# A change to a kernel

A Trainium2 kernel in raw Bass. Each change is traced through the code before it is run; then its result is given, and at the end why.

## The inputs

From the reference program:

~~~python
kernel_name = 'mk_prb_d2_jaxref_r8_58c9eb'
~~~

The reference program's inputs, by name, type and shape:

~~~text
L0_attn_hidden_states: float32 [2, 1024, 128]
L0_attn_q_w: float32 [768, 128]
L0_attn_k_w: float32 [768, 128]
L0_attn_v_w: float32 [192, 128]
L0_attn_a_w: float32 [6, 128]
L0_attn_b_w: float32 [6, 128]
L0_attn_g_w: float32 [192, 128]
L0_attn_o_w: float32 [128, 192]
L0_attn_conv_q_w: float32 [768, 4]
L0_attn_conv_k_w: float32 [768, 4]
L0_attn_conv_v_w: float32 [192, 4]
L0_attn_A_log: float32 [6]
L0_attn_dt_bias: float32 [6]
L0_attn_norm_weight: float32 [192]
L0_ffn_Wqkv: float32 [6, 128, 3072]
L0_ffn_q_scale: float32 [6, 64]
L0_ffn_k_scale: float32 [6, 64]
L0_ffn_Wo: float32 [6, 1024, 128]
L0_ffn_ln_g: float32 [6, 128]
L0_ffn_ln_b: float32 [6, 128]
L0_ffn_W1: float32 [6, 128, 682]
L0_ffn_b1: float32 [6, 682]
L0_ffn_W2: float32 [6, 341, 128]
L0_ffn_b2: float32 [6, 128]
L1_attn_Wq: float32 [128, 128]
L1_attn_bq: float32 [128]
L1_attn_Wk: float32 [128, 128]
L1_attn_bk: float32 [128]
L1_attn_Wv: float32 [128, 128]
L1_attn_bv: float32 [128]
L1_attn_Wo: float32 [128, 128]
L1_attn_bo: float32 [128]
L1_ffn_col_emb: float32 [16, 128]
L1_ffn_gate_w1: float32 [128, 64]
L1_ffn_gate_b1: float32 [64]
L1_ffn_gate_w2: float32 [64, 16]
L1_ffn_gate_b2: float32 [16]
L1_ffn_W_cols: float32 [16, 128, 32]
L1_ffn_b_cols: float32 [16, 32]
L1_ffn_proj_w: float32 [512, 128]
L1_ffn_proj_b: float32 [128]
L1_ffn_ln_g: float32 [128]
L1_ffn_ln_b: float32 [128]
~~~

## The kernel

This version passes the check below. Parts that the changes do not touch are left out, as marked.

~~~python
from contextlib import ExitStack
import numpy as np
import concourse.bass as bass
from concourse import mybir
F32 = mybir.dt.float32
BF16 = mybir.dt.bfloat16
I32 = mybir.dt.int32
ALU = mybir.AluOpType
ACT = mybir.ActivationFunctionType
AX = mybir.AxisListType.X
P = 128
BATCH, SEQ, D = 2, 1024, 128
NT = BATCH * SEQ // P
TB = SEQ // P
NEG = -1e30
EXP_MAX = 87.0
def buffers(nc, ctx):
    taken = []
    def sb(name, shape, dt=F32):
        return ctx.enter_context(nc.sbuf_tensor(name, shape, dt))
    def ps(name, shape, dt=F32):
        return ctx.enter_context(nc.psum_tensor(name, shape, dt))
    def sem(name):
        taken.append(nc.alloc_semaphore(name))
        return taken[-1]
    def clear():
        if taken:
            nc.clear_and_free_semaphores(taken)
            nc.all_engine_barrier()
# ... lines 30 to 44 left out
        last = eng.tensor_tensor(y, tmp, y, ALU.mult)
# ... lines 46 to 48 left out
def normalise(nc, x, xn, xnT, ident, tag):
    GT = 4
    with ExitStack() as ctx:
        sb, ps, sem = buffers(nc, ctx)
# ... lines 53 to 57 left out
        st_rdy, mv_rdy, rs_rdy, centred, xn_rdy, tp_done, xnT_rdy, tick = (sem(f"{tag}_{s}") for s in (
            "st_rdy", "mv_rdy", "rs_rdy", "centred", "xn_rdy", "tp_done", "xnT_rdy", "tick"))
# ... lines 60 to 98 left out
        sb, ps, sem = buffers(nc, ctx)
        qT = sb("qT", [P, GH, BATCH * SEQ])
        kT = sb("kT", [P, GH, BATCH * SEQ])
# ... lines 102 to 109 left out
            xnT = first.enter_context(nc.sbuf_tensor("xnT", [P, BATCH, KCONV - 1 + SEQ], F32))
# ... lines 111 to 120 left out
GH, HK, HV, KCONV = 6, 128, 32, 4
KD, VD = GH * HK, GH * HV
VB = [(0, 128), (128, VD - 128)]
# ... lines 124 to 131 left out
        sb, ps, sem = buffers(nc, ctx)
# ... lines 133 to 155 left out
        w_ld = sem("d_w_ld")
        init = sem("d_init")
        unit_rdy = sem("d_unit_rdy")
        proj_done = sem("d_proj_done")
# ... lines 160 to 175 left out
        tick = {e: sem(f"d_tick_{e}") for e in ("pe", "act", "dve", "pool")}
# ... lines 177 to 345 left out
        sb, ps, sem = buffers(nc, ctx)
# ... lines 347 to 350 left out
        def each(name, shape, dt=F32):
# ... lines 352 to 366 left out
        knT, inv, invT, out = kt_in, kt_in, gt, bv
# ... lines 368 to 385 left out
        init = sem("c_init")
        tile_in, turned, kn_rdy, m1_rdy, kb_rdy, kdec_rdy = (sems(x) for x in
            ("tile_in", "turned", "kn_rdy", "m1_rdy", "kb_rdy", "kdec_rdy"))
# ... lines 389 to 392 left out
        u_done, u_rdy, w_done, t_rdy, tt_done, tt_rdy, ttf_rdy = (sems(x) for x in
            ("u_done", "u_rdy", "w_done", "t_rdy", "tt_done", "tt_rdy", "ttf_rdy"))
        po_done, rhs_step, d_done, d_rdy, od_done, s_step, s_rdy, o_step, out_rdy = (sems(x) for x in
            ("po_done", "rhs_step", "d_done", "d_rdy", "od_done", "s_step", "s_rdy", "o_step", "out_rdy"))
        tick = {e: sem(f"c_tick_{e}") for e in ("pe", "act", "dve", "pool")}
# ... lines 398 to 643 left out
        sb, ps, sem = buffers(nc, ctx)
        nw = sb("o_nw", [P, VD])
        wo = sb("o_wo", [P, len(VB), D])
# ... lines 647 to 650 left out
        on = [sb(f"o_on{i}", [P, VD]) for i in range(2)]
        oT = [sb(f"o_oT{i}", [P, len(VB), P]) for i in range(2)]
        tp = [ps(f"o_tp{i}", [P, 512]) for i in range(2)]
        yp = [ps(f"o_yp{i}", [P, 512]) for i in range(2)]
        x_ld, w_ld, ms_rdy, rs_rdy, on_rdy, tp_done, oT_rdy, y_done, x_rdy, tick = (sem("o_" + s) for s in (
            "x_ld", "w_ld", "ms_rdy", "rs_rdy", "on_rdy", "tp_done", "oT_rdy", "y_done", "x_rdy", "tick"))
# ... lines 657 to 720 left out
    wo = np.zeros((len(VB) * P, D), np.float32)
# ... lines 722 to 724 left out
DEPTH, HEADS, DH, WIN = 6, 16, 64, 32
INNER = HEADS * DH
DFF = int(D * 4 * 2 / 3)
HP = HEADS // 2
NWIN = P // WIN
FB = [(0, 128), (128, 128), (256, DFF - 256)]
C_QKV, C_V, C_WO = 0, 2 * INNER, 3 * INNER
# ... lines 732 to 737 left out
WPARTS = [(0, 1300), (1300, 2600), (2600, 3900), (3900, NWC)]
TILES = DEPTH * NT
GT = 4
GROUPS = TILES // GT
FIRST_SLOT, LAST_SLOT = -3, TILES + 5
RN = 2 * HEADS + GT
NEWTON = 11
# ... lines 745 to 750 left out
def local_layers(nc, x, h0, ident, identb, dram):
    with ExitStack() as ctx:
        sb, ps, sem = buffers(nc, ctx)
        H = sb("l_H", [P, BATCH, SEQ + 1])
# ... lines 755 to 757 left out
        maskb = sb("l_maskb", [P, 2, 2 * WIN], BF16)
# ... lines 759 to 766 left out
        qT = [sb(f"l_qT{i}", [P, HP, P]) for i in range(2)]
        kT = sb("l_kT", [P, HP, WIN + 2 * P])
# ... lines 769 to 774 left out
        pT = sb("l_pT", [P, HP, P])
        oT = sb("l_oT", [P, HP, P])
        xt = sb("l_xt", [P, GT, D])
        st = sb("l_st", [P, GT, 6])
        mv = sb("l_mv", [P, GT, 2])
        shift = sb("l_shift", [P, GT])
        xn = sb("l_xn", [P, GT, D])
        xnT = sb("l_xnT", [P, 512])
# ... lines 783 to 786 left out
        A = [ps(f"l_A{i}", [P, 512]) for i in range(2)]
        S = ps("l_S", [P, HEADS, 2 * WIN])
        T = [ps(f"l_T{i}", [P, 512]) for i in range(2)]
        O = [ps(f"l_O{i}", [P, 512]) for i in range(2)]
        const_ld = sem("l_const_ld")
        w_ld = [sem(f"l_w_ld{i}") for i in range(2)]
        tab_ld = [sem(f"l_tab_ld{i}") for i in range(2)]
        init = sem("l_init")
# ... lines 795 to 799 left out
        s_done, mx_rdy, sd_rdy, e_rdy, rs_sum, rs_rdy, p_rdy = (sem("l_" + s) for s in (
            "s_done", "mx_rdy", "sd_rdy", "e_rdy", "rs_sum", "rs_rdy", "p_rdy"))
        v_done, v_rdy, vw_rdy = (sem("l_" + s) for s in ("v_done", "v_rdy", "vw_rdy"))
        pT_done, pT_rdy, pv_done, oT_rdy, y_done, h_rdy = (sem("l_" + s) for s in (
            "pT_done", "pT_rdy", "pv_done", "oT_rdy", "y_done", "h_rdy"))
        x_done, x_rdy, st_rdy, mv_rdy, var_rdy, xn_rdy, xnT_done, xnT_rdy = (sem("l_" + s) for s in (
            "x_done", "x_rdy", "st_rdy", "mv_rdy", "var_rdy", "xn_rdy", "xnT_done", "xnT_rdy"))
# ... lines 807 to 813 left out
        def cols(m, n=P):
            t = m % NT
            return H[:, t // TB, P * (t % TB):P * (t % TB) + n]
# ... lines 817 to 821 left out
        def has(m):
            return 0 <= m < TILES
        @block.sync
        def _(sp):
            def weights(layer, part):
                c0, c1 = WPARTS[part]
                sp.dma_start(wts[layer % 2][:, c0:c1], dram["l_wts"][layer, :, c0:c1]).then_inc(w_ld[layer % 2], 16)
# ... lines 829 to 869 left out
        def _(pe):
# ... lines 871 to 899 left out
            def scores(m, pairs):
                p = m % 2
                if pairs[0] == 0:
                    pe.wait_ge(qkT_rdy, 4 * m + 4)
                    if p == 0:
                        pe.wait_ge(kc_rdy, m // 2 + 1)
                for pair in pairs:
                    for wd in range(NWIN):
                        for e in range(2):
                            r = slice(DH * e, DH * e + DH)
                            last = pe.matmul(S[WIN * wd:WIN * wd + WIN, HP * e + pair, :],
                                             qT[p][r, pair, WIN * wd:WIN * wd + WIN],
                                             kT[r, pair, P * p + WIN * wd:P * p + WIN * wd + 2 * WIN],
                                             start=False, stop=True, skip_group_check=True)
                if pairs[-1] == HP - 1:
                    last.then_inc(s_done, 1)
# ... lines 916 to 925 left out
            def values(m):
                p, n = m % 2, m + 1
                pe.wait_ge(pT_rdy, 2 * m + 2)
                pe.wait_ge(vw_rdy, VW_TOTAL[m])
                pe.wait_ge(v_rdy, 2 * min(n, TILES - 1) + 2)
                if n == TILES:
                    pe.wait_ge(oT_rdy, 2 * m)
                if group_at(n, 1) is not None:
                    pe.wait_ge(x_rdy, group_at(n, 1) + 1)
                if group_at(n, 2) is not None:
                    pe.wait_ge(xnT_rdy, group_at(n, 2) + 1)
                if group_at(n, 3) is not None:
                    pe.wait_ge(gl_rdy, 3 * group_at(n, 3) + 3)
                    pe.wait_ge(u_rdy, 3 * group_at(n, 3) + 1)
                if group_at(n, 4) is not None:
                    pe.wait_ge(f_rdy, group_at(n, 4) + 1)
                if group_at(n, 5) is not None and group_at(n, 5) >= GROUPS - 4:
                    pe.wait_ge(back_rdy, group_at(n, 5) - (GROUPS - 4) + 1)
                for i in range(4):
                    for wd in range(NWIN):
                        for bank in range(2):
                            for e in range(2):
                                pair, half = 4 * bank + i, e ^ bank
                                r = slice(DH * e, DH * e + DH)
                                if (wd, e) == (1, 0) or (wd, e) == (3, 1):
                                    keys = vn[p][r, e, DH * pair:DH * pair + DH]
                                else:
                                    keys = vw[p][r, wd, DH * pair:DH * pair + DH]
                                last = pe.matmul(O[bank][DH * half:DH * half + DH, P * i + WIN * wd:P * i + WIN * wd + WIN], keys,
                                                 pT[r, pair, WIN * wd:WIN * wd + WIN], start=True, stop=True,
                                                 skip_group_check=True)
                last.then_inc(pv_done, 1)
# ... lines 958 to 1021 left out
            for g in range(4):
                for i in range(GT):
                    last = pe.transpose(banks[g][:, P * i:P * i + P], h0[:, GT * g + i, :], ident[:])
# ... lines 1025 to 1083 left out
        def _(act):
# ... lines 1085 to 1104 left out
            def keep_qkT(m, c):
# ... lines 1106 to 1108 left out
                if c < 2:
                    if m >= 2:
                        act.wait_ge(s_done, m - 1)
                    dst = qT[p][:, 4 * c:4 * c + 4, :]
                else:
                    if m >= 1:
                        act.wait_ge(s_done, m)
                    dst = kT[:, 4 * (c - 2):4 * (c - 2) + 4, WIN + P * p:WIN + P * p + P]
# ... lines 1117 to 1134 left out
            def normed(n, k):
                act.wait_ge(shift_rdy, k + 1)
                act.wait_ge(xnT_done, k)
                for i in range(GT):
                    c = 2 * HEADS + i
                    last = act.activation(xn[:, i, :], xt[:, i, :], ACT.Identity, scale=rn[n % 2][:, c:c + 1], bias=shift[:, i:i + 1])
                last.then_inc(xn_rdy, 1)
            def gelu(k, i):
# ... lines 1143 to 1145 left out
                act.activation(gl[0:cn, i, :], O[i % 2][0:cn, :], ACT.Gelu,
                               bias=wts[(k // 4) % 2][0:cn, C_B1 + i:C_B1 + i + 1]).then_inc(gl_rdy, 1)
# ... lines 1148 to 1192 left out
        def _(dve):
# ... lines 1194 to 1230 left out
            def inverse_roots(n, m):
                low, y, t, base = ss[m % 2][:], rn[m % 2][:], rn_t[:], NEWTON * m
# ... lines 1233 to 1269 left out
            def lone_roots(k):
                low, y, t, base = ss[0][:, 2 * HEADS:], rn[0][:, 2 * HEADS:], rn_t[:, 2 * HEADS:], NEWTON * TILES + NEWTON * (k - GROUPS + 2)
# ... lines 1272 to 1312 left out
            def result(k):
                g = k % 4
                part = x[:, GT * g:GT * g + GT, :].rearrange("p a d -> p (a d)")
# ... lines 1316 to 1322 left out
            for b in range(BATCH):
                last = dve.memset(H[DH:P, b, 0:1], 0.0)
# ... lines 1325 to 1370 left out
        def _(pool):
# ... lines 1372 to 1374 left out
            def scale(m):
# ... lines 1376 to 1385 left out
            def keys_before(m):
                if m >= 2:
                    pool.wait_ge(s_done, m - 1)
                if m % TB == 0:
                    pool.memset(kT[:, :, 0:WIN], 0.0).then_inc(kc_rdy, 1)
                else:
                    pool.wait_ge(qkT_rdy, 4 * m)
                    pool.tensor_copy(kT[:, :, 0:WIN], kT[:, :, 2 * P:2 * P + WIN]).then_inc(kc_rdy, 1)
            def probs(m):
# ... lines 1395 to 1397 left out
                pool.tensor_tensor(pn[:].rearrange("p a e k -> p e a k"), sd[m % 2][:].rearrange("p (e a) k -> p e a k", e=2),
                                   rs[:].rearrange("p (e a o) -> p e a o", e=2, o=1).to_broadcast([P, 2, HP, 2 * WIN]),
                                   ALU.mult).then_inc(p_rdy, 1)
            def table(layer, a):
                pool.wait_ge(tab_ld[layer % 2], 32 * (layer // 2 + 1))
                pool.tensor_tensor(tab[layer % 2][:, a, :, :], tab[layer % 2][:, a, :, :],
                                   scales[layer % 2][:, a:a + 1, :].to_broadcast([P, TB, DH]), ALU.mult).then_inc(tab_rdy, 1)
# ... lines 1405 to 1422 left out
def local_layer_constants():
# ... lines 1424 to 1427 left out
    base = (half + np.float32(0.4 * DH)) / np.float32(1.4 * DH)
    power = (pos - SEQ // 2) / np.float32(WIN // 2)
    scale = np.concatenate([base[None, :] ** power[:, None]] * 2, -1).astype(np.float32)
    cos, sin = np.cos(freqs), np.sin(freqs)
    sign = np.where(np.arange(DH) < DH // 2, -1, 1).astype(np.float32)
    tabs = np.stack([cos * scale * 8.0, sin * sign * scale * 8.0, cos / scale, sin * sign / scale])
    tables = tabs.reshape(4, TB, P, DH).transpose(2, 0, 1, 3).astype(np.float32)
    i, j = np.arange(P)[:, None, None] % WIN, np.arange(2 * WIN)[None, None, :]
    out = (j < i) | (j > i + WIN)
    first = (np.arange(2)[None, :, None] == 1) & (np.arange(P)[:, None, None] < WIN) & (j < WIN)
    mask = np.where(out | first, np.float32(NEG), np.float32(0))
    return np.ascontiguousarray(tables), np.ascontiguousarray(mask)
def pack_local_weights(Wqkv, q_scale, k_scale, Wo, ln_g, ln_b, W1, b1, W2, b2):
    wts = np.zeros((DEPTH, P, NWC), np.float32)
    wts[:, :, C_QKV:C_V] = Wqkv[:, :, 0:2 * INNER]
    wts[:, :, C_V:C_WO] = Wqkv[:, :, 2 * INNER:].reshape(DEPTH, P, HP, 2, DH).transpose(0, 1, 3, 2, 4).reshape(DEPTH, P, INNER)
    Wo = Wo.reshape(DEPTH, HP, 2, DH, D).copy()
    Wo[:, HP // 2:] = Wo[:, HP // 2:, ::-1]
    wts[:, :, C_WO:C_W1] = Wo.reshape(DEPTH, HP, P, D).transpose(0, 2, 1, 3).reshape(DEPTH, P, HP * D)
    wts[:, :, C_W1:C_W2] = W1
    for f, (c0, cn) in enumerate(FB):
        wts[:, 0:cn, C_W2 + D * f:C_W2 + D * f + D] = W2[:, c0:c0 + cn]
        wts[:, 0:cn, C_B1 + f] = b1[:, DFF + c0:DFF + c0 + cn]
        wts[:, 0:cn, C_B1 + 3 + f] = b1[:, c0:c0 + cn]
    wts[:, :, C_LN], wts[:, :, C_LN + 1], wts[:, :, C_B2] = ln_g, ln_b, b2
    swap = lambda s: np.concatenate([s[:, DH // 2:], s[:, :DH // 2]], 1)
    scales = np.concatenate([q_scale, swap(q_scale), k_scale, swap(k_scale)], 1)
# ... lines 1455 to 1705 stand in the diff
def column_mixture(nc, x, xn, xnT, ident, dram):
    with ExitStack() as ctx:
        sb, ps, sem = buffers(nc, ctx)
        w = sb("m_w", [P, CB * P])
        pw = sb("m_pw", [P, CB, D])
        gw1 = sb("m_gw1", [P, GATE_H])
        gw2 = sb("m_gw2", [GATE_H, NCOL])
        bcol = sb("m_bcol", [P, CB + 1])
        rows = sb("m_rows", [1, NCOL + D])
        lng = sb("m_lng", [P, 2, D])
        emb = sb("m_emb", [NCOL, D])
        spread = sb("m_spread", [NCOL, CB * P])
        order = sb("m_order", [P, NCOL])
        ones_row = sb("m_ones_row", [1, P])
# ... lines 1720 to 1737 left out
        (w_ld, emb_step, ess_rdy, ers_step, embT_done, embT_rdy, xss_rdy, xrs_step, g_done, g_rdy, sim_done, gat_done, step, act_step,
         wT_done, wT_rdy, sp_done, comb_rdy, y_done, y_rdy, st_rdy, mv_rdy, rs_step, out_step, init, tick, ptick) = (sem("m_" + s) for s in (
# ... lines 1740 to 1744 left out
        loads = ((w[:], "m_w"), (pw[:], "m_pw"), (gw1[:], "m_gw1"), (gw2[:], "m_gw2"), (bcol[:], "m_bcol"), (rows[:], "m_rows"),
                 (emb[:], "m_emb"), (spread[:], "m_spread"))
        wide = ((lng[:].rearrange("p a d -> p (a d)"), "m_lng", 2 * D), (order[:], "m_order", NCOL))
        LOADED = 16 * (len(loads) + len(wide))
# ... lines 1749 to 1752 left out
        def _(sp):
            for dst, name in loads:
                sp.dma_start(dst, dram[name]).then_inc(w_ld, 16)
            for dst, name, n in wide:
                sp.dma_start(dst, dram[name].broadcast_to([P, n])).then_inc(w_ld, 16)
        @block.tensor
        def _(pe):
            pe.wait_ge(w_ld, LOADED)
            pe.wait_ge(init, 1)
            for g in range(NG):
                for c in range(1 + CB):
# ... lines 1764 to 1767 left out
                    pe.matmul(gp[n % 4][0:m, :], lhs, xnT[:, 512 * g:512 * g + 512], start=True, stop=True).then_inc(g_done, 1)
            pe.wait_ge(ers_step, RSQRT_STEPS + 1)
            pe.transpose(yp[0][:, 0:NCOL], emb[:], ident[0:NCOL, 0:NCOL]).then_inc(embT_done, 1)
# ... lines 1771 to 1793 left out
            for g in range(NG):
# ... lines 1795 to 1797 left out
                for k in range(4):
# ... lines 1799 to 1801 left out
                    for c in range(CB):
                        mm = pe.matmul(yt, cT[:, c, P * t:P * t + P], pw[:, c, :], start=False, stop=(c == CB - 1),
                                       skip_group_check=True)
                mm.then_inc(y_done, 1)
        @block.scalar
        def _(act):
            act.wait_ge(w_ld, LOADED)
            for g in range(NG):
                for c in range(1 + CB):
                    n = g * (1 + CB) + c
                    act.wait_ge(g_done, n + 1)
                    if c == 0:
                        ins = act.activation(hT[:, 512 * g:512 * g + 512], gp[n % 4][0:GATE_H, :], ACT.Gelu,
                                             bias=bcol[0:GATE_H, CB:CB + 1])
                    else:
                        ins = act.activation(cT[:, c - 1, 512 * g:512 * g + 512], gp[n % 4][:], ACT.Gelu, bias=bcol[:, c - 1:c])
# ... lines 1818 to 1821 left out
            act.activation(sg[:], sg[:], ACT.Exp, scale=-1.0).then_inc(act_step, 1)
            act.wait_ge(step, MIX_EX)
            act.activation(ex[:], ex[:], ACT.Exp).then_inc(act_step, 1)
            for g in range(NG):
                act.wait_ge(wT_done, g + 1)
                act.activation(wT[:, 512 * g:512 * g + 512], gp[g][0:NCOL, :], ACT.Copy).then_inc(wT_rdy, 1)
        @block.vector
        def _(dve):
            dve.memset(ones_row[:], 1.0).then_inc(init, 1)
            dve.tensor_tensor(xsq[:], xn[:], xn[:], ALU.mult).then_inc(xss_rdy, 1)
            dve.wait_ge(w_ld, LOADED)
            dve.tensor_tensor(esq[:], emb[:], emb[:], ALU.mult).then_inc(emb_step, 1)
            dve.wait_ge(emb_step, 1)
            dve.tensor_reduce(ess[:], esq[:], AX, ALU.add).then_inc(ess_rdy, 1)
            dve.wait_ge(xss_rdy, 1)
            dve.tensor_reduce(xss[:], xsq[:], AX, ALU.add).then_inc(xss_rdy, 1)
# ... lines 1838 to 1840 left out
            def link(ins):
                nonlocal steps
                steps += 1
                ins.then_inc(step, 1)
# ... lines 1845 to 1867 left out
            for g in range(NG):
                for c in range(CB):
                    n = g * CB + c
                    dve.wait_ge(sp_done, n + 1)
                    part = cT[:, c, 512 * g:512 * g + 512]
                    dve.tensor_tensor(part, part, gp[n % 4][:], ALU.mult).then_inc(comb_rdy, 1)
            for g in range(NG):
                s = slice(4 * g, 4 * g + 4)
                dve.wait_ge(y_done, g + 1)
# ... lines 1877 to 1884 left out
            dve.tensor_tensor(y[:], y[:], mv[:, :, 0:1].to_broadcast([P, NT, D]), ALU.subtract).then_inc(out_step, 1)
# ... lines 1886 to 1889 left out
            dve.tensor_tensor(y[:], y[:], lng[:, 0:1, :].to_broadcast([P, NT, D]), ALU.mult).then_inc(out_step, 1)
            dve.tensor_tensor(x[:], x[:], lng[:, 1:2, :].to_broadcast([P, NT, D]), ALU.add).then_inc(out_step, 1)
# ... lines 1892 to 1904 left out
def pack_mixture_weights(W_cols, b_cols, gate_b1, gate_b2, proj_w, proj_b, ln_g, ln_b):
    w = np.ascontiguousarray(W_cols.transpose(1, 0, 2).reshape(D, NCOL * NNEU))
    pw = np.ascontiguousarray(proj_w.reshape(CB, P, D).transpose(1, 0, 2))
    bcol = np.zeros((P, CB + 1), np.float32)
    bcol[:, 0:CB] = b_cols.reshape(CB, P).T
    bcol[0:GATE_H, CB] = gate_b1
    return w, pw, bcol, np.concatenate([gate_b2, proj_b])[None], np.concatenate([ln_g, ln_b])[None]
def mixture_constants():
    spread = (np.arange(CB * P)[None, :] // NNEU == np.arange(NCOL)[:, None]).astype(np.float32)
    return spread, np.arange(NCOL, 0, -1, dtype=np.float32)[None]
def program(nc, dram):
    with ExitStack() as ctx:
        sb, ps, sem = buffers(nc, ctx)
        x = sb("x", [P, NT, D])
        xn = sb("xn", [P, NT, D])
        ident = sb("ident", [P, P])
        identb = sb("identb", [P, P], BF16)
        loaded, stored = sem("loaded"), sem("stored")
        with nc.Block() as block:
            @block.sync
            def _(sp):
                for dst, src in ((x[:], dram["x"].rearrange("(t p) d -> p t d", p=P)), (ident[:], dram["ident"]),
                                 (identb[:], dram["identb"])):
                    sp.dma_start(dst, src).then_inc(loaded, 16)
                sp.wait_ge(loaded, 48)
        gated_delta(nc, x, xn, ident, identb, dram)
        local_layers(nc, x, xn, ident, identb, dram)
# ... lines 1932 to 1938 stand in the diff
            def _(sp):
                sp.dma_start(dram["out"].rearrange("(t p) d -> p t d", p=P), x[:]).then_inc(stored, 16)
                sp.wait_ge(stored, 16)
def kernel(L0_attn_hidden_states, L0_attn_q_w, L0_attn_k_w, L0_attn_v_w, L0_attn_a_w, L0_attn_b_w, L0_attn_g_w, L0_attn_o_w,
           L0_attn_conv_q_w, L0_attn_conv_k_w, L0_attn_conv_v_w, L0_attn_A_log, L0_attn_dt_bias, L0_attn_norm_weight,
           L0_ffn_Wqkv, L0_ffn_q_scale, L0_ffn_k_scale, L0_ffn_Wo, L0_ffn_ln_g, L0_ffn_ln_b, L0_ffn_W1, L0_ffn_b1, L0_ffn_W2,
           L0_ffn_b2, L1_attn_Wq, L1_attn_bq, L1_attn_Wk, L1_attn_bk, L1_attn_Wv, L1_attn_bv, L1_attn_Wo, L1_attn_bo,
           L1_ffn_col_emb, L1_ffn_gate_w1, L1_ffn_gate_b1, L1_ffn_gate_w2, L1_ffn_gate_b2, L1_ffn_W_cols, L1_ffn_b_cols,
           L1_ffn_proj_w, L1_ffn_proj_b, L1_ffn_ln_g, L1_ffn_ln_b):
    import concourse.bacc as bacc
    from concourse.bass_utils import run_bass_kernel_spmd
    import ml_dtypes
    A = np.ascontiguousarray
    bf16 = ml_dtypes.bfloat16
    w_qkv, w_abg, w_conv, wo = pack_delta_weights(*[A(a) for a in (
        L0_attn_q_w, L0_attn_k_w, L0_attn_v_w, L0_attn_a_w, L0_attn_b_w, L0_attn_g_w, L0_attn_o_w,
        L0_attn_conv_q_w, L0_attn_conv_k_w, L0_attn_conv_v_w)])
    tri, causal, blocks = delta_constants()
    l_wts, l_scales = pack_local_weights(*[A(a) for a in (
# ... lines 1958 to 1965 stand in the diff
    arrays = {"x": A(L0_attn_hidden_states).reshape(-1, D), "ident": np.eye(P, dtype=np.float32), "identb": np.eye(P, dtype=bf16),
              "d_w_qkv": w_qkv, "d_w_abg": w_abg, "d_w_conv": w_conv, "d_wo": wo, "d_dt_bias": A(L0_attn_dt_bias)[None],
# ... lines 1968 to 1975 stand in the diff
    dram = {k: nc.dram_tensor("in_" + k, a.shape, mybir.dt.from_np(a.dtype), kind="ExternalInput").ap() for k, a in arrays.items()}
    dram["out"] = nc.dram_tensor("result", (BATCH * SEQ, D), F32, kind="ExternalOutput").ap()
    program(nc, dram)
    r = run_bass_kernel_spmd(nc, [{"in_" + k: a for k, a in arrays.items()}], core_ids=[0])
    return r.results[0]["result"].reshape(BATCH, SEQ, D)
~~~

## The check

Each version is built for the chip and then run in the instruction-level simulator with its race detector on. The run must end, and the outputs must be finite and agree with the reference within bounds. A version can fail by a data race, a semaphore race, a deadlock, NaN or inf, wrong values, a read of memory that it has not written, or a refusal by the build. The simulator fills memory that was never written with NaN and refuses most reads of bytes that still belong to an earlier tile.

## Change 1, to the kernel above

~~~diff
--- before.py
+++ after.py
@@ -1455,251 +1455,278 @@
     return wts, np.ascontiguousarray(scales)
 AH, AD = 16, D // 16
 SPAN = 3 * P
-APR = AH // 2
-VW = 32
-QUADS = AH * VW // P
-def windowed_attention(nc, x, xnT, ident, identb, dram):
+QUADS, GROUP = 4, 4
+VW, VS = 32, 16
+RING = 3
+def windowed_attention(nc, x, xnT, ident, dram):
     with ExitStack() as ctx:
         sb, ps, sem = buffers(nc, ctx)
-        w = sb("a_w", [P, 3, D])
-        wo = sb("a_wo", [P, QUADS, D])
-        bias = sb("a_bias", [P, 2])
-        bias_q = sb("a_bias_q", [P, 1])
-        row_b = sb("a_row_b", [1, 2, D])
-        ones_row = sb("a_ones_row", [1, P])
-        heads = sb("a_heads", [P, AH])
-        spread = sb("a_spread", [P, P])
-        maskb = sb("a_mask", [P, NT, 2, P], BF16)
-        qT = sb("a_qT", [P, NT * P])
-        kT = sb("a_kT", [P, P + NT * P + P])
-        v = sb("a_v", [P, NT + 2, AH, AD])
-        vwin = [sb(f"a_vwin{i}", [P, 3, AH, VW]) for i in range(2)]
-        qz = sb("a_qz", [P, AH, P])
-        negmax = sb("a_negmax", [P, APR, 2])
-        pr = [sb(f"a_pr{i}", [P, 2, SPAN]) for i in range(2)]
-        pT = [sb(f"a_pT{i}", [P, 2, SPAN]) for i in range(4)]
-        oT = sb("a_oT", [P, QUADS * P])
-        inv = sb("a_inv", [P, QUADS * P])
-        s_ps = [ps(f"a_s{i}", [P, 2, 512]) for i in range(2)]
-        t_ps = ps("a_t", [P, 2, 512])
+        w = sb("a_w", [P, 2 * QUADS + 1, D])
+        wo = sb("a_wo", [P, D])
+        bias = sb("a_bias", [P, 2 * QUADS])
+        bias_q = sb("a_bias_q", [P, QUADS])
+        row_b = sb("a_row_b", [P, 2, D])
+        mask = sb("a_mask", [P, SPAN])
+        qT = sb("a_qT", [P, QUADS, NT * P])
+        kT = sb("a_kT", [P, QUADS, NT * P])
+        v = sb("a_v", [P, NT, AH * VS + VS])
+        junk = [sb(f"a_junk{i}", [P, SPAN]) for i in range(2)]
+        negmax = [sb(f"a_negmax{i}", [P, QUADS, P]) for i in range(2)]
+        pT = [sb(f"a_pT{i}", [P, AH, SPAN]) for i in range(RING)]
+        oS = sb("a_oS", [P, 512])
+        inv = sb("a_inv", [P, AH])
+        on = sb("a_on", [P, D])
+        onT = sb("a_onT", [P, P])
+        s_ps = [ps(f"a_s{i}", [P, 512]) for i in range(GROUP)]
+        t_ps = [ps(f"a_t{i}", [P, 512]) for i in range(2)]
+        m_ps = ps("a_m", [P, 512])
         o_ps = ps("a_o", [P, 512])
-        y_ps = ps("a_y", [P, 512])
-        (w_ld, init, bq_rdy, proj_done, proj_rdy, v_rdy, vwin_rdy, qz_rdy, s_done, mx_rdy, p_rdy, t_done, t_rdy, pv_done,
-         oT_rdy, sum_done, inv_rdy, on_rdy, y_done, x_rdy) = (sem("a_" + s) for s in (
-            "w_ld init bq_rdy proj_done proj_rdy v_rdy vwin_rdy qz_rdy s_done mx_rdy p_rdy t_done t_rdy pv_done "
-            "oT_rdy sum_done inv_rdy on_rdy y_done x_rdy").split())
-        tick = {e: sem(f"a_tick_{e}") for e in ("pe", "act", "dve", "pool")}
+        (w_ld, init, bo_rdy, bq_rdy, proj_done, q_rdy, k_rdy, v_done, v_rdy, s_done, mx_rdy, nm_done, qa_rdy, t_done, p_rdy, sel_rdy,
+         pv_done, oS_rdy, ot_done, inv_rdy, on_rdy, onT_done, onT_rdy, y_done, x_rdy) = (sem("a_" + s) for s in (
+            "w_ld init bo_rdy bq_rdy proj_done q_rdy k_rdy v_done v_rdy s_done mx_rdy nm_done qa_rdy t_done p_rdy sel_rdy "
+            "pv_done oS_rdy ot_done inv_rdy on_rdy onT_done onT_rdy y_done x_rdy").split())
         NC = NT * P // 512
-        ACT_TURNS = (1, 4, 7)
-        loads = ((w, "a_w"), (wo, "a_wo"), (bias, "a_bias"), (row_b, "a_row_b"), (heads, "a_heads"), (spread, "a_spread"),
-                 (maskb, "a_mask"))
-        LOADED = 16 * len(loads)
+        loads = ((w[:], "a_w"), (wo[:], "a_wo"), (bias[:], "a_bias"), (mask[:], "a_mask"))
+        LOADED = 16 * (len(loads) + 1)
+        TURNED, VALUED = 2, 4
+        STEPS = NT + VALUED
         block = ctx.enter_context(nc.Block())
-        def by_tile(eng, tile, last):
-            tile(0, 0, True)
-            with eng.Fori(0, NT // 2 - 1) as j:
-                tile(j * 2 + 1, 1, False)
-                tile(j * 2 + 2, 0, False)
-            tile(NT - 1, 1, False)
-            last(NT - 1)
+        def has(t):
+            return 0 <= t < NT
+        def near(t):
+            return -1 if t % TB else 0, 1 if t % TB < TB - 1 else 0
+        def cols(t):
+            lo, hi = near(t)
+            return P * (1 + lo), P * (2 + hi)
+        def around(t):
+            lo, hi = near(t)
+            return slice(P * (t + lo), P * (t + hi + 1))
         @block.sync
         def _(sp):
             for dst, name in loads:
-                sp.dma_start(dst[:], dram[name]).then_inc(w_ld, 16)
+                sp.dma_start(dst, dram[name]).then_inc(w_ld, 16)
+            sp.dma_start(row_b[:].rearrange("p a d -> p (a d)"), dram["a_row_b"].broadcast_to([P, 2 * D])).then_inc(w_ld, 16)
         @block.tensor
         def _(pe):
+            def scores(t, h):
+                j, g = h // GROUP, h % GROUP
+                r, (c0, c1) = slice(VW * g, VW * g + VW), cols(t)
+                n = AH * t + h
+                if n >= GROUP:
+                    pe.wait_ge(mx_rdy, n - GROUP + 1)
+                pe.matmul(s_ps[g][:, c0:c1], qT[r, j, P * t:P * t + P], kT[r, j, around(t)], start=True, stop=True)\
+                  .then_inc(s_done, 1)
+            def turned(t, h):
+                j, g = h // GROUP, h % GROUP
+                r, (c0, c1) = slice(VW * g, VW * g + VW), cols(t)
+                n = AH * t + h
+                if n >= 2:
+                    pe.wait_ge(p_rdy, n - 1)
+                if h == 0:
+                    pe.wait_ge(qa_rdy, min(t + near(t)[1], NT - 1) + 1)
+                pe.matmul(t_ps[h % 2][:, c0:c1], kT[r, j, P * t:P * t + P], qT[r, j, around(t)], start=True, stop=True)\
+                  .then_inc(t_done, 1)
+            def turn_maxima(t):
+                pe.wait_ge(mx_rdy, AH * t + AH)
+                if t >= VALUED - 1:
+                    pe.wait_ge(on_rdy, t - VALUED + 2)
+                for j in range(QUADS):
+                    mm = pe.transpose(m_ps[:, P * j:P * j + P], negmax[t % 2][:, j, :], ident[:])
+                mm.then_inc(nm_done, 1)
+            def values(t, quads):
+                lo, hi = near(t)
+                if quads[0] == 0:
+                    pe.wait_ge(sel_rdy, QUADS * (t + hi) + QUADS)
+                    pe.wait_ge(x_rdy, t)
+                for j in quads:
+                    for a in range(lo, hi + 1):
+                        for g in range(GROUP):
+                            h = GROUP * j + g
+                            q0 = P * (1 - a)
+                            mm = pe.matmul(o_ps[VW * g:VW * g + VW, P * j:P * j + P], v[:, t + a, VS * h:VS * h + VW],
+                                           pT[(t + a) % RING][:, h, q0:q0 + P], start=(a == lo), stop=(a == hi),
+                                           skip_group_check=True)
+                mm.then_inc(pv_done, 1)
+            def turn_out(t):
+                pe.wait_ge(oS_rdy, t + 1)
+                pe.wait_ge(qa_rdy, min(t + VALUED - 1, NT - 1) + 1)
+                for j in range(QUADS):
+                    mm = pe.transpose(m_ps[:, P * j:P * j + P], oS[:, P * j:P * j + P], ident[:])
+                mm.then_inc(ot_done, 1)
+            def turn_heads(t):
+                pe.wait_ge(on_rdy, t + 1)
+                pe.transpose(o_ps[:, 0:P], on[:], ident[:]).then_inc(onT_done, 1)
+            def project_out(t):
+                pe.wait_ge(onT_rdy, t + 1)
+                pe.matmul(o_ps[:, P:P + D], onT[:], wo[:], start=True, stop=True).then_inc(y_done, 1)
             pe.wait_ge(w_ld, LOADED)
-            pe.wait_ge(init, 1)
-            for a in range(2):
-                for c in range(NC):
-                    n = NC * a + c
+            for c in range(NC):
+                for i in range(2 * QUADS):
+                    j, n = i // 2, c * QUADS + i // 2
                     if n >= 2:
-                        pe.wait_ge(proj_rdy, n - 1)
-                    pe.matmul(s_ps[n % 2][:, 0, :], w[:, a, :], xnT[:, 512 * c:512 * c + 512], start=True, stop=True)\
-                      .then_inc(proj_done, 1)
-            for t in range(NT):
-                if t >= 2:
-                    pe.wait_ge(v_rdy, t - 1)
-                else:
-                    pe.wait_ge(proj_rdy, 2 * NC - 1 + t)
-                pe.matmul(s_ps[t % 2][:, 0, 0:D], ones_row[:], row_b[:, 0, :], start=True, stop=False)
-                pe.matmul(s_ps[t % 2][:, 0, 0:D], xnT[:, P * t:P * t + P], w[:, 2, :], start=False, stop=True)\
-                  .then_inc(proj_done, 1)
-            pe.wait_ge(v_rdy, NT)
-            def scores(t, p):
-                q = t * APR + p
-                pe.wait_ge(p_rdy, q - 2 + 3)
-                pe.wait_ge(qz_rdy, q * 2 + 2)
-                for e in range(2):
-                    pe.matmul(s_ps[p % 2][:, e, 0:SPAN], qz[:, 2 * p + e, :], kT[:, bass.ds(t * P, SPAN)], start=True,
-                              stop=False, skip_group_check=True)
-                for e in range(2):
-                    s = s_ps[p % 2][:, e, 0:SPAN].rearrange("q (a k) -> q a k", a=3)[:, 0:3:2, :]
-                    mm = pe.matmul(s, identb[:], maskb[:, bass.ds(t, 1), :, :].rearrange("q o a k -> q (o a) k"),
-                                   start=False, stop=True, skip_group_check=True)
-                mm.then_inc(s_done, 1)
-            def turn(t, p):
-                q = t * APR + p
-                pe.wait_ge(t_rdy, q + 1)
-                pe.wait_ge(p_rdy, q + 1 + 2)
-                for e in range(2):
-                    for a in range(3):
-                        mm = pe.transpose(t_ps[:, e, P * a:P * a + P], pr[p % 2][:, e, P * a:P * a + P], ident[:])
-                mm.then_inc(t_done, 1)
-            def values(t, c, par):
-                q = t * APR + 2 * c
-                pe.wait_ge(t_rdy, q + 3)
-                if c == 0:
-                    pe.wait_ge(vwin_rdy, t + 1)
-                    pe.wait_ge(oT_rdy, t + 1)
-                pe.sem_inc(tick["pe"], 1)
-                for a in range(3):
-                    for g in range(4):
-                        mm = pe.matmul(o_ps[VW * g:VW * g + VW, P * c:P * c + P], vwin[par][:, a, 4 * c + g, :],
-                                       pT[(g // 2) + 2 * (c % 2)][:, g % 2, P * a:P * a + P], start=(a == 0), stop=(a == 2),
-                                       skip_group_check=True)
-                mm.then_inc(pv_done, 2)
-            def spread_sums(t):
-                pe.wait_ge(oT_rdy, t + 2)
-                pe.wait_ge(x_rdy, t + 1)
-                pe.matmul(y_ps[:], spread[:], oT[:], start=True, stop=True).then_inc(sum_done, 1)
-            def project_out(t):
-                pe.wait_ge(on_rdy, (t + 1) * QUADS)
-                pe.matmul(y_ps[:, 0:D], ones_row[:], row_b[:, 1, :], start=True, stop=False)
-                for c in range(QUADS):
-                    mm = pe.matmul(y_ps[:, 0:D], oT[:, P * c:P * c + P], wo[:, c, :], start=False, stop=(c == QUADS - 1))
-                mm.then_inc(y_done, 1)
-            def tile(t, par, first):
-                for p in range(APR + 2):
-                    if p < APR:
-                        scores(t, p)
-                    if 1 <= p <= APR:
-                        turn(t, p - 1)
-                    if p >= 3 and p % 2 == 1:
-                        values(t, (p - 3) // 2, par)
-                    if p == 1 and not first:
-                        spread_sums(t - 1)
-                    if p == 7 and not first:
-                        project_out(t - 1)
-            def last(t):
-                spread_sums(t)
-                project_out(t)
-            by_tile(pe, tile, last)
+                        pe.wait_ge(q_rdy if i % 2 == 0 else k_rdy, n - 1)
+                    pe.matmul(s_ps[2 * (j % 2) + i % 2][:], w[:, QUADS * (i % 2) + j, :], xnT[:, 512 * c:512 * c + 512],
+                              start=True, stop=True).then_inc(proj_done, 1)
+            for c in range(NC):
+                if c >= 2:
+                    pe.wait_ge(v_rdy, c - 1)
+                for k in range(4):
+                    t = 4 * c + k
+                    mm = pe.matmul(t_ps[c % 2][:, P * k:P * k + P], xnT[:, P * t:P * t + P], w[:, 2 * QUADS, :], start=True, stop=True,
+                                   skip_group_check=True)
+                mm.then_inc(v_done, 1)
+            pe.wait_ge(q_rdy, NC * QUADS)
+            pe.wait_ge(k_rdy, NC * QUADS)
+            pe.wait_ge(v_rdy, NC)
+            pe.wait_ge(init, 2)
+            for s in range(STEPS):
+                if has(s):
+                    for h in range(GROUP):
+                        scores(s, h)
+                if has(s - 1):
+                    turn_maxima(s - 1)
+                if has(s - VALUED):
+                    values(s - VALUED, (0, 1))
+                for h in range(GROUP, AH):
+                    if has(s):
+                        scores(s, h)
+                    if has(s - TURNED):
+                        turned(s - TURNED, h - GROUP)
+                    if h == 7 and has(s - VALUED):
+                        values(s - VALUED, (2, 3))
+                    if h == 11 and has(s - VALUED):
+                        turn_out(s - VALUED)
+                if has(s - VALUED):
+                    turn_heads(s - VALUED)
+                for h in range(AH - GROUP, AH):
+                    if has(s - TURNED):
+                        turned(s - TURNED, h)
+                if has(s - VALUED):
+                    project_out(s - VALUED)
         @block.scalar
         def _(act):
             act.wait_ge(bq_rdy, 1)
-            for a in range(2):
-                for c in range(NC):
-                    n = NC * a + c
-                    act.wait_ge(proj_done, n + 1)
-                    dst = qT[:, 512 * c:512 * c + 512] if a == 0 else kT[:, P + 512 * c:P + 512 * c + 512]
-                    act.activation(dst, s_ps[n % 2][:, 0, :], ACT.Identity, bias=bias_q[:] if a == 0 else bias[:, 1:2],
-                                   scale=float(AD) ** -0.5 if a == 0 else 1.0).then_inc(proj_rdy, 1)
-            for t in range(NT):
-                act.wait_ge(proj_done, 2 * NC + t + 1)
-                act.activation(v[:, t + 1, :, :], s_ps[t % 2][:, 0, 0:D].rearrange("k (h d) -> k h d", h=AH), ACT.Copy)\
-                   .then_inc(v_rdy, 1)
-            act.wait_ge(v_rdy, NT)
-            def window(t, par):
-                act.wait_ge(pv_done, (t - 1) * APR + 2 * APR)
-                act.sem_inc(tick["act"], 1)
-                act.activation(vwin[par][:, :, :, 0:AD], v[:, bass.ds(t, 3), :, :], ACT.Copy).then_inc(vwin_rdy, 1)
-            def weights(t, p):
-                q = t * APR + p
-                act.wait_ge(mx_rdy, q + 1)
-                for e in range(2):
-                    ins = act.activation(pr[p % 2][:, e, :], s_ps[p % 2][:, e, 0:SPAN], ACT.Exp, bias=negmax[:, p, e:e + 1])
-                ins.then_inc(p_rdy, 1)
-            def keep_turned(t, p):
-                q = t * APR + p
-                act.wait_ge(t_done, q + 1)
-                act.activation(pT[p % 4][:], t_ps[:, :, 0:SPAN], ACT.Copy).then_inc(t_rdy, 1)
+            for c in range(NC):
+                for j in range(QUADS):
+                    act.wait_ge(proj_done, 2 * (c * QUADS + j) + 1)
+                    act.activation(qT[:, j, 512 * c:512 * c + 512], s_ps[2 * (j % 2)][:], ACT.Identity, bias=bias_q[:, j:j + 1],
+                                   scale=float(AD) ** -0.5).then_inc(q_rdy, 1)
+            def weights(t, h):
+                c0, c1 = cols(t)
+                if t >= RING:
+                    past = t - RING
+                    act.wait_ge(pv_done, 2 * (past + near(past)[1]) + (1 if h < AH // 2 else 2))
+                act.wait_ge(t_done, AH * t + h + 1)
+                act.activation(pT[t % RING][:, h, c0:c1], t_ps[h % 2][:, c0:c1], ACT.Exp).then_inc(p_rdy, 1)
             def keep_out(t):
-                act.wait_ge(pv_done, (t + 1) * APR + 2 * APR)
-                act.activation(oT[:], o_ps[:], ACT.Copy).then_inc(oT_rdy, 1)
-            def tile(t, par, first):
-                window(t, par)
-                for p in range(APR + 1):
-                    if p < APR:
-                        weights(t, p)
-                    if p >= 1 and (p - 1) in ACT_TURNS:
-                        keep_turned(t, p - 1)
-                    if p == 0 and not first:
-                        keep_out(t - 1)
-            by_tile(act, tile, keep_out)
+                act.wait_ge(pv_done, 2 * t + 2)
+                act.wait_ge(ot_done, t)
+                act.activation(oS[:], o_ps[:], ACT.Copy).then_inc(oS_rdy, 1)
+            def keep_heads(t):
+                act.wait_ge(onT_done, t + 1)
+                act.wait_ge(y_done, t)
+                act.activation(onT[:], o_ps[:, 0:P], ACT.Copy).then_inc(onT_rdy, 1)
+            for s in range(STEPS):
+                for h in range(AH):
+                    if h == 4 and has(s - VALUED):
+                        keep_out(s - VALUED)
+                    if h == 12 and has(s - VALUED):
+                        keep_heads(s - VALUED)
+                    if has(s - TURNED):
+                        weights(s - TURNED, h)
         @block.vector
         def _(dve):
-            dve.memset(ones_row[:], 1.0)
-            dve.memset(kT[:, 0:P], 0.0)
-            dve.memset(kT[:, P + NT * P:], 0.0)
-            dve.memset(v[:], 0.0)
-            dve.memset(vwin[0][:], 1.0)
-            dve.memset(vwin[1][:], 1.0).then_inc(init, 1)
-            dve.sem_inc(p_rdy, 2)
-            dve.sem_inc(pv_done, 2 * APR)
-            for s in (t_rdy, oT_rdy, x_rdy):
-                dve.sem_inc(s, 1)
-            dve.wait_ge(w_ld, LOADED)
-            dve.tensor_scalar(bias_q[:], bias[:, 0:1], float(AD) ** -0.5, None, ALU.mult).then_inc(bq_rdy, 1)
-            def maxima(t, p):
-                q = t * APR + p
-                dve.wait_ge(s_done, q + 1)
-                dve.tensor_reduce(negmax[:, p, :], s_ps[p % 2][:, :, 0:SPAN], AX, ALU.max, negate=True).then_inc(mx_rdy, 1)
-            def keep_turned(t, p):
-                q = t * APR + p
-                dve.wait_ge(t_done, q + 1)
-                dve.tensor_copy(pT[p % 4][:], t_ps[:, :, 0:SPAN]).then_inc(t_rdy, 1)
-            def divide(t, c):
-                quad = slice(P * c, P * c + P)
-                dve.wait_ge(sum_done, t + 1)
-                dve.reciprocal(inv[:, quad], y_ps[:, quad]).then_inc(inv_rdy, 1)
-                dve.wait_ge(inv_rdy, t * QUADS + c + 1)
-                dve.tensor_tensor(oT[:, quad], oT[:, quad], inv[:, quad], ALU.mult).then_inc(on_rdy, 1)
+            def maxima(t, h):
+                n = AH * t + h
+                c0, c1 = cols(t)
+                j, g = h // GROUP, h % GROUP
+                dve.wait_ge(s_done, n + 1)
+                if t >= 2 and h == 0:
+                    dve.wait_ge(nm_done, t - 1)
+                if n >= 2:
+                    dve.wait_ge(mx_rdy, n - 1)
+                dve.tensor_tensor_reduce(junk[n % 2][:, c0:c1], s_ps[g][:, c0:c1], mask[:, c0:c1], -1.0, 3.0e38, ALU.add, ALU.min,
+                                         accum_out=negmax[t % 2][:, j, VW * g + AD:VW * g + AD + 1]).then_inc(mx_rdy, 1)
+            def shift(t):
+                q = qT[:, :, P * t:P * t + P]
+                dve.wait_ge(nm_done, t + 1)
+                dve.tensor_tensor(q, m_ps[:].rearrange("p (j q) -> p j q", j=QUADS), q, ALU.add).then_inc(qa_rdy, 1)
+            def divide(t):
+                heads = m_ps[:].rearrange("q (h e) -> q h e", h=AH)
+                dve.wait_ge(ot_done, t + 1)
+                dve.reciprocal(inv[:], heads[:, :, AD]).then_inc(inv_rdy, 1)
+                dve.wait_ge(inv_rdy, t + 1)
+                dve.wait_ge(onT_done, t)
+                dve.tensor_tensor(on[:].rearrange("q (h e) -> q h e", h=AH), heads[:, :, 0:AD],
+                                  inv[:].rearrange("q (h o) -> q h o", o=1).to_broadcast([P, AH, AD]), ALU.mult).then_inc(on_rdy, 1)
             def add(t):
                 dve.wait_ge(y_done, t + 1)
-                xt = x[:, bass.ds(t, 1), :].rearrange("q a d -> q (a d)")
-                dve.tensor_tensor(xt, xt, y_ps[:, 0:D], ALU.add).then_inc(x_rdy, 1)
-            def tile(t, par, first):
-                for p in range(APR + 1):
-                    if p < APR:
-                        maxima(t, p)
-                    if 2 <= p < 2 + QUADS and not first:
-                        divide(t - 1, p - 2)
-                    if p >= 1 and (p - 1) not in ACT_TURNS:
-                        keep_turned(t, p - 1)
-                    if p == APR and not first:
-                        add(t - 1)
-            def last(t):
-                for c in range(QUADS):
-                    divide(t, c)
-                add(t)
-                dve.wait_ge(x_rdy, NT + 1)
-            by_tile(dve, tile, last)
+                dve.tensor_tensor(x[:, t, :], o_ps[:, P:P + D], x[:, t, :], ALU.add).then_inc(x_rdy, 1)
+            for i in range(2):
+                last = dve.memset(negmax[i][:], 0.0)
+            last.then_inc(init, 1)
+            dve.wait_ge(w_ld, LOADED)
+            dve.tensor_scalar(bias_q[:], bias[:, 0:QUADS], float(AD) ** -0.5, None, ALU.mult).then_inc(bq_rdy, 1)
+            for c in range(NC):
+                for j in range(QUADS):
+                    dve.wait_ge(proj_done, 2 * (c * QUADS + j) + 2)
+                    dve.tensor_scalar(kT[:, j, 512 * c:512 * c + 512], s_ps[2 * (j % 2) + 1][:], bias[:, QUADS + j:QUADS + j + 1], None,
+                                      ALU.add).then_inc(k_rdy, 1)
+            dve.wait_ge(init, 2)
+            for c in range(NC):
+                dve.wait_ge(v_done, c + 1)
+                dve.tensor_tensor(v[:, 4 * c:4 * c + 4, 0:AH * VS].rearrange("k t (h d) -> k t h d", h=AH)[:, :, :, 0:AD], t_ps[c % 2][:].rearrange("k (t h d) -> k t h d", t=4, h=AH),
+                                  row_b[:, 0:1, :].rearrange("k o (h d) -> k o h d", h=AH).to_broadcast([P, 4, AH, AD]),
+                                  ALU.add).then_inc(v_rdy, 1)
+            dve.wait_ge(bo_rdy, 1)
+            for s in range(STEPS + 1):
+                if has(s - VALUED - 1):
+                    add(s - VALUED - 1)
+                if has(s):
+                    for h in range(GROUP):
+                        maxima(s, h)
+                if has(s - 1):
+                    shift(s - 1)
+                for h in range(GROUP, AH):
+                    if has(s):
+                        maxima(s, h)
+                    if h == 11 and has(s - VALUED):
+                        divide(s - VALUED)
+            dve.wait_ge(x_rdy, NT)
         @block.gpsimd
         def _(pool):
+            pool.memset(v[:], 1.0).then_inc(init, 1)
             pool.wait_ge(w_ld, LOADED)
-            pool.wait_ge(proj_rdy, 2 * NC)
-            def tile(t, par, first):
-                for h in range(AH):
-                    if not first and h % 2 == 0:
-                        pool.wait_ge(s_done, t * APR - APR + h // 2 + 1)
-                        pool.sem_inc(tick["pool"], 1)
-                    pool.tensor_tensor(qz[:, h, :], qT[:, bass.ds(t * P, P)], heads[:, h:h + 1].to_broadcast([P, P]),
-                                       ALU.mult).then_inc(qz_rdy, 1)
-            by_tile(pool, tile, lambda t: None)
-def pack_attention_weights(Wq, Wk, Wv, Wo):
-    wo = np.zeros((4, VW, QUADS, D), np.float32)
-    wo[:, 0:AD] = Wo.reshape(QUADS, 4, AD, D).transpose(1, 2, 0, 3)
-    return np.ascontiguousarray(np.stack([Wq, Wk, Wv], 1)), wo.reshape(P, QUADS, D)
+            pool.tensor_tensor(x[:], x[:], row_b[:, 1:2, :].to_broadcast([P, NT, D]), ALU.add).then_inc(bo_rdy, 1)
+            def clear(t, j):
+                lo, hi = near(t)
+                heads = slice(GROUP * j, GROUP * j + GROUP)
+                pool.wait_ge(p_rdy, AH * t + GROUP * j + GROUP)
+                if lo == -1:
+                    part = pT[t % RING][:, heads, 0:P]
+                    last = pool.affine_select(out=part, in_=part, pattern=[[0, GROUP], [1, P]], compare_op=ALU.is_ge, fill=0.0,
+                                              base=0, channel_multiplier=-1)
+                if hi == 1:
+                    part = pT[t % RING][:, heads, 2 * P:3 * P]
+                    last = pool.affine_select(out=part, in_=part, pattern=[[0, GROUP], [-1, P]], compare_op=ALU.is_ge, fill=0.0,
+                                              base=0, channel_multiplier=1)
+                last.then_inc(sel_rdy, 1)
+            for t in range(NT):
+                for j in range(QUADS):
+                    clear(t, j)
+def pack_attention_weights(Wq, Wk, Wv, Wo, bq, bk):
+    def spread(m):
+        out = np.zeros(m.shape[:-1] + (QUADS, GROUP, VW), np.float32)
+        out[..., 0:AD] = m.reshape(m.shape[:-1] + (QUADS, GROUP, AD))
+        return out.reshape(m.shape[:-1] + (QUADS, P))
+    bias = np.concatenate([spread(bq), spread(bk)]).T.copy()
+    bias[AD::VW, QUADS:] = 1.0
+    return (np.ascontiguousarray(np.concatenate([spread(Wq), spread(Wk), Wv[:, None]], 1)), np.ascontiguousarray(Wo),
+            np.ascontiguousarray(bias))
 def attention_constants():
     i, j = np.arange(P)[:, None], np.arange(P)[None, :]
-    before, behind = j < i, j > i
-    never = np.ones((P, P), bool)
-    tiles = [np.stack([never if t % TB == 0 else before, never if t % TB == TB - 1 else behind], 1) for t in range(NT)]
-    mask = np.where(np.stack(tiles, 1), np.float32(NEG), np.float32(0))
-    heads = (np.arange(P)[:, None] // AD == np.arange(AH)[None, :]).astype(np.float32)
-    spread = (i == j // VW * VW + AD).astype(np.float32)
-    return mask, heads, spread
+    mask = np.stack([j < i, np.zeros((P, P), bool), j > i], 1)
+    return np.ascontiguousarray(np.where(mask, np.float32(NEG), np.float32(0)).reshape(P, SPAN))
 NCOL, NNEU = 16, 32
 GATE_H = D // 2
 CB = NCOL * NNEU // P
@@ -1932,7 +1959,7 @@
         with ExitStack() as second:
             xnT = second.enter_context(nc.sbuf_tensor("xnT2", [P, NT * P], F32))
             normalise(nc, x, xn, lambda t, n: xnT[:, P * t:P * (t + n)], ident, "n1")
-            windowed_attention(nc, x, xnT, ident, identb, dram)
+            windowed_attention(nc, x, xnT, ident, dram)
             column_mixture(nc, x, xn, xnT, ident, dram)
         with nc.Block() as block:
             @block.sync
@@ -1958,8 +1985,8 @@
         L0_ffn_Wqkv, L0_ffn_q_scale, L0_ffn_k_scale, L0_ffn_Wo, L0_ffn_ln_g, L0_ffn_ln_b, L0_ffn_W1, L0_ffn_b1, L0_ffn_W2,
         L0_ffn_b2)])
     l_tables, l_mask = local_layer_constants()
-    a_mask, a_heads, a_spread = attention_constants()
-    a_w, a_wo = pack_attention_weights(*[A(a) for a in (L1_attn_Wq, L1_attn_Wk, L1_attn_Wv, L1_attn_Wo)])
+    a_mask = attention_constants()
+    a_w, a_wo, a_bias = pack_attention_weights(*[A(a) for a in (L1_attn_Wq, L1_attn_Wk, L1_attn_Wv, L1_attn_Wo, L1_attn_bq, L1_attn_bk)])
     m_w, m_pw, m_bcol, m_rows, m_lng = pack_mixture_weights(*[A(a) for a in (
         L1_ffn_W_cols, L1_ffn_b_cols, L1_ffn_gate_b1, L1_ffn_gate_b2, L1_ffn_proj_w, L1_ffn_proj_b, L1_ffn_ln_g, L1_ffn_ln_b)])
     m_spread, m_order = mixture_constants()
@@ -1968,8 +1995,8 @@
               "d_a_log": A(L0_attn_A_log)[None], "d_nw": A(L0_attn_norm_weight)[None], "d_tri": tri,
               "d_causal": causal.astype(bf16), "d_blocks": blocks.astype(bf16),
               "l_wts": l_wts, "l_scales": l_scales, "l_tables": l_tables, "l_mask": A(l_mask).astype(bf16),
-              "a_w": a_w, "a_wo": a_wo, "a_bias": A(np.stack([A(L1_attn_bq), A(L1_attn_bk)], 1)),
-              "a_row_b": A(np.stack([A(L1_attn_bv), A(L1_attn_bo)])[None]), "a_heads": a_heads, "a_spread": a_spread, "a_mask": a_mask.astype(bf16),
+              "a_w": a_w, "a_wo": a_wo, "a_bias": a_bias, "a_mask": a_mask,
+              "a_row_b": A(np.concatenate([A(L1_attn_bv), A(L1_attn_bo)])[None]),
               "m_w": m_w, "m_pw": m_pw, "m_gw1": A(L1_ffn_gate_w1), "m_gw2": A(L1_ffn_gate_w2), "m_bcol": m_bcol,
               "m_rows": m_rows, "m_emb": A(L1_ffn_col_emb), "m_spread": m_spread, "m_lng": m_lng, "m_order": m_order}
     nc = bacc.Bacc("TRN2", target_bir_lowering=False, num_devices=1)
~~~

### Trace

1. Hunks in order.
 - Constants: `APR` goes; `QUADS, GROUP = 4, 4`, `VW, VS = 32, 16` and `RING = 3` arrive, and `identb` leaves the signature.
 - Buffers: `qT`/`kT` become [128, 4, 2048], `pT` a ring of three [128, 16, 384], `negmax` two [128, 4, 128], `v` [128, 16, 272]. PSUM holds `s_ps` x4, `t_ps` x2, `m_ps`, `o_ps`.
 - Semaphores: a new list of 25 replaces 20 plus four ticks.
 - sync: four loads plus a broadcast of `row_b`.
 - PE: a step loop with `scores`, `turn_maxima`, `turned`, `values`, `turn_out`, `turn_heads`, `project_out`.
 - ACT: `q_rdy` evacuation, `weights`, `keep_out`, `keep_heads`.
 - DVE: `maxima`, `shift`, `divide`, `add`.
 - Pool: memset of `v`, output bias into `x`, `affine_select` on `pT`.
 - Host: padded weights, bias with ones rows, [128, 384] mask; call and array names follow.

2. Space. PSUM is 4 + 2 + 1 + 1 = 8 banks of 2 KiB, exactly the eight available. SBUF per partition: qT and kT 65536 bytes, pT 73728, v 17408, w 4608, negmax 4096, junk 3072, oS 2048, mask 1536, row_b 1024, wo, on and onT 512 each, and about 112 small, 174704 in all. The outer x, xn, xnT2 and identities add 25344, giving 200048. The Trainium skill's SBUF page leaves about 208 KiB (212992) usable. It fits.

3. Loads and names. `LOADED` is 16 * 5 = 80 and five DMAs increment `w_ld`. `a_mask` is [128, 384], `a_bias` [128, 8], `a_w` [128, 9, 128], and `a_row_b` [1, 256] is broadcast. All match their tiles. ACT reads `bias_q` only after `bq_rdy`, which follows DVE's own `w_ld` wait.

4. Projection. For c=0, j=0,1 the banks are s_ps[0], [1], [2], [3]. At n=2 PE waits `q_rdy >= 1` for bank 0 and `k_rdy >= 1` for bank 1, the readers of those banks. At the last trip, n=15 waits for 14, which covers n=13, the previous owner. ACT reads banks 0 and 2, DVE 1 and 3. The v pass uses t_ps[c % 2]; c=2 waits `v_rdy >= 1`. `v` is set to 1.0 by Pool, and DVE waits `init >= 2` before writing data into it. That total needs both increments, so neither can stand in for the other.

5. Is the arithmetic of the augmented row sound? Padded weights leave qT row 32g+8 at 0, and `bias[AD::VW, QUADS:] = 1.0` makes that kT row 1, so raw scores gain nothing. `maxima` puts the negated maximum in `negmax` column 32g+8, its transpose lands on partition 32g+8, and `shift` adds it to qT. `turned` then yields score minus maximum, keys on partitions. Query tile t with key tile t+a is found at column P*(1-a), as `q0` says. The Pool select keeps i >= p on the left block and p >= i on the right, the reverse of the mask. The values agree.

6. Early banks. `scores(t, h)` writes s_ps[g] from row tile g, each row tile in its own bank; n=4 waits `mx_rdy >= 1`, the reader of bank 0. `turned` alternates two t_ps banks: row tiles 0 and 2 share bank 0, but n=2 waits `p_rdy >= 1`, so the earlier matmul and its read are over. The PSUM page's warning on row tiles is met by that wait. In `values`, for each quadrant g, quad j finishes its accumulation over a before j+1 starts, so a start flag clearing the bank's bits does no harm.

7. DVE's first trips. `junk[n % 2]` at n=2 waits `mx_rdy >= 1`. `negmax[t % 2]` at t=2 waits `nm_done >= 1`, the transpose of tile 0. `tensor_tensor_reduce` takes one PSUM and one SBUF input. Its builder rules are not printed; nothing in view refuses it.

8. `m_ps` has two users: maxima transposes read by `shift`, and output transposes read by `divide`. The lines are, in `turn_maxima`, `if t >= VALUED - 1: pe.wait_ge(on_rdy, t - VALUED + 2)`, and in `turn_out`, `pe.wait_ge(oS_rdy, t + 1)` and `pe.wait_ge(qa_rdy, min(t + VALUED - 1, NT - 1) + 1)`. Does the first wait name a tile already turned out? With VALUED = 4:
 - Steps 1 to 3: `turn_maxima(0)`, `(1)`, `(2)`; t < 3, no `on_rdy` wait.
 - Step 4: PE issues scores(4, 0..3), then `turn_maxima(3)`. As t = 3 >= 3, it waits `on_rdy >= 3 - 4 + 2 = 1`.

9. Who raises `on_rdy` to 1? Only `divide` increments it, and `divide(0)` first does `dve.wait_ge(ot_done, t + 1)`, so `ot_done >= 1`. Only `turn_out` increments `ot_done`. `turn_out(0)` is called under `if h == 11 and has(s - VALUED)`, first true at s = 4, in the loop after `turn_maxima(s - 1)` of the same step. PE is one in-order stream, and the blocked wait sits in front of `values(0, ...)` and `turn_out(0)`.

10. Could an initial credit satisfy it? The removed code had `dve.sem_inc` calls giving starting values; this version has none, and no other line touches `on_rdy`. The off-by-one can be checked from the middle: at step s the latest earlier `turn_out` is s-5 = t-4, whose count is t-3, while the wait asks for t-2. So every t >= 3 asks for an output turned later in its own step.

11. Do the others reach step 4? At step 2, turned(0, 0) waits `qa_rdy >= 2`. DVE gives it in `shift(1)`, after `nm_done >= 2` from `turn_maxima(1)`, issued earlier in that step. At step 3, turned(1, 0) needs `qa_rdy >= 3`, from `shift(2)`, likewise fed. ACT's ring wait begins only at t = 3, PE step 5. PE therefore arrives at step 4 normally. DVE there finishes maxima(4, 0..3) and stops in `shift(3)` on `nm_done >= 4`, which `turn_maxima(3)` never gives. ACT stops before `keep_out(0)` on `pv_done >= 2`. Nothing is left to move.

12. Remaining places, briefly. Pool adds the bias to `x` before `bo_rdy`, which DVE awaits before any `add`. The `o_ps` reuse waits on `x_rdy` and the `pT` ring wait both belong to steps never completed.

13. Weighing. The spaces, projection and first tiles close on printed waits. The cycle from `turn_maxima(3)` to `divide(0)` to `turn_out(0)` and back through PE program order holds on every schedule. No earlier fault was found; an unseen operand rule for `tensor_tensor_reduce` is the only rival. The forecast is a deadlock at step 4 of the attention loop.

Verdict before the run: it deadlocks (chance of passing: 3 in 100).

### Result

The version deadlocked.

~~~text
DeadlockException: Deadlock detected!
simulate(): machine quiescent with 30 timeline(s) still parked — deadlock:
  core 0 I-37957: parked on SemWait { wait: SyncWait { sync_type: semaphore, id: 122, ant_name: Some("a_on_rdy"), wait_mode: sem_ge_imm, wait_value: Some(1), wait_reg: None }, receive_overhead_ns: 29 }
  core 0 I-39867: parked on SemWait { wait: SyncWait { sync_type: semaphore, id: 115, ant_name: Some("a_t_done"), wait_mode: sem_ge_imm, wait_value: Some(33), wait_reg: None }, receive_overhead_ns: 8 }
  core 0 I-40878: parked on SemWait { wait: SyncWait { sync_type: semaphore, id: 113, ant_name: Some("a_nm_done"), wait_mode: sem_ge_imm, wait_value: Some(4), wait_reg: None }, receive_overhead_ns: 7 }
[cut]
~~~

## Trying a fix

Steps 8 to 10 found it. PE is I-37957, parked on `a_on_rdy` for 1 in `turn_maxima(3)`; `a_nm_done` for 4 is `shift(3)` and `a_t_done` for 33 is `weights(2, 0)`, both starved behind it. The wait must count tile t - VALUED, turned out one step earlier.

~~~diff
--- before.py
+++ after.py
@@ -1529,6 +1529,6 @@
             def turn_maxima(t):
                 pe.wait_ge(mx_rdy, AH * t + AH)
-                if t >= VALUED - 1:
-                    pe.wait_ge(on_rdy, t - VALUED + 2)
+                if t >= VALUED:
+                    pe.wait_ge(on_rdy, t - VALUED + 1)
                 for j in range(QUADS):
                     mm = pe.transpose(m_ps[:, P * j:P * j + P], negmax[t % 2][:, j, :], ident[:])
~~~

At step t + 1 the last output turned is tile t - 4, whose `divide` brings `on_rdy` to t - 3, the count now asked. `m_ps` stays guarded: `turn_out` awaits the latest `shift`, and `turn_heads` awaits `divide`. The later waits on `pv_done`, `x_rdy`, `onT_done` and `p_rdy` were followed through one full step and the tail without a cycle. The remaining risk is a race or wrong value in steps that had never run, such as the `pT` ring or the `o_ps` reuse. Chance of passing: 85 in 100.

The patched version passed the check.

The run confirms that the attention loop ends, without a race and with values in bounds; the patched version was not run on a chip. The patch cures the fault and gives up no overlap and no part of the change. It adds no order either: `turn_heads(t - 4)`, issued one step before `turn_maxima(t)`, already awaits `on_rdy` at t - 3. No other printed place shows the slip, and no run tested any hunk alone.

## Why change 1 failed

The rule: an in-order engine must not wait for a count that only its own later instruction can bring about. Here `on_rdy` comes from `divide`, fed through `ot_done` by PE's own `turn_out`, so the wait may ask only for outputs already turned out. Before the change the maxima needed no transpose and shared no bank with the output; `spread_sums` waited on `oT_rdy` and `x_rdy`, each given a first count by `dve.sem_inc`.

A chip would hang too (not run): the wait can never be met, and the Trainium skill's page on debugging hangs lists unsatisfiable semaphore waits as a cause.

The trace in hindsight. Steps 8 to 10 decided it and hold, save for the words "no other line touches `on_rdy`" in step 10: `turn_heads` waits on it too, but no line other than the one in `divide` raises it.

Step 11 is false in "ACT stops before `keep_out(0)` on `pv_done >= 2`". At s = 4 ACT reaches `weights(2, 0)` before `keep_out` at `h == 4`, and waits there for `t_done >= 33`. Its DVE stop, `nm_done >= 4`, is right.

Step 7 left the rules for `tensor_tensor_reduce` open as not printed. The run reached the simulator and the patched version passed, so the builder accepts it and the values hold. No run showed a second fault.

To carry over. When a buffer, such as a PSUM bank, gets a second user in a software-pipelined loop, compare each reuse wait's count with what the same in-order engine has already issued to feed it, at the first trip where the guard becomes true.
